# A change to a kernel

A Trainium2 kernel in Tile. Each change is traced through the code before it is run; then its result is given, and at the end why.

## The inputs

From the reference program:

~~~python
kernel_name = 'mk_conv_preact_d4_conv_nchw128_c5f77c'
~~~

The reference program's inputs, by name, type and shape:

~~~text
x: float32 [8, 128, 56, 56]
L0_conv_W_qkv: float32 [128, 384]
L0_conv_b_qkv: float32 [384]
L0_conv_lepe_w: float32 [128, 1, 3, 3]
L0_conv_lepe_b: float32 [128]
L0_conv_W_o: float32 [128, 128]
L0_conv_b_o: float32 [128]
L1_conv_gamma: float32 [128]
L1_conv_beta: float32 [128]
L1_conv_w_in: float32 [256, 128]
L1_conv_b_in: float32 [256]
L1_conv_w_ih: float32 [512, 256]
L1_conv_b_ih: float32 [512]
L1_conv_w_hh: float32 [512, 512]
L1_conv_b_hh: float32 [512]
L1_conv_w_out: float32 [128, 512]
L1_conv_b_out: float32 [128]
L2_conv_w3: float32 [128, 128, 3, 3]
L2_conv_w1: float32 [128, 128]
L2_conv_b: float32 [128, 128]
L3_conv_w1: float32 [128, 128, 3, 3]
L3_conv_w2: float32 [128, 128, 3, 3]
L3_conv_gamma1: float32 [128]
L3_conv_beta1: float32 [128]
L3_conv_mean1: float32 [128]
L3_conv_var1: float32 [128]
L3_conv_gamma2: float32 [128]
L3_conv_beta2: float32 [128]
L3_conv_mean2: float32 [128]
L3_conv_var2: float32 [128]
~~~

## The kernel

This version passes the check below. Parts that the changes do not touch are left out, as marked.

~~~python
import itertools
from contextlib import ExitStack
import ml_dtypes
import numpy as np
import concourse.bass as bass
import concourse.tile as tile
from concourse import mybir
from concourse._compat import with_exitstack
F32 = mybir.dt.float32
I32 = mybir.dt.int32
BF16 = mybir.dt.bfloat16
U32 = mybir.dt.uint32
# ... lines 13 to 15 left out
PSUM = bass.MemoryType.PSUM
P = 128
B = 8
HW = 56
NPX = HW * HW
NW = 7
WS = 8
NWIN = NW * NW
WPX = WS * WS
BLK = NW * WPX
NBLK = NPX // BLK
TOPK = 4
QSCALE = 128.0 ** -0.5
RIN, RH = 256, 512
KI, KH = RIN // P, RH // P
PW = HW + 2
EPS = 1e-5
NCH = 17
TC = 186
LEAD = NCH * TC - NPX
WARM = 56
CL = P // 4
# ... lines 38 to 40 left out
def conv_stack_kernel(ctx: ExitStack, tc: tile.TileContext, a: dict, out: bass.AP):
    nc = tc.nc
    const = ctx.enter_context(tc.tile_pool(name="const", bufs=1))
    xpool = ctx.enter_context(tc.tile_pool(name="x", bufs=1))
    small = ctx.enter_context(tc.tile_pool(name="small", bufs=2))
    dram = ctx.enter_context(tc.tile_pool(name="dram", bufs=1, space=bass.MemoryType.DRAM))
    X = xpool.tile([P, B, NPX], F32, name="X")
    xkeep = dram.tile([B, P, NPX], F32, name="xkeep")
    def load_const(name, shape, pool=None):
        t = (pool or const).tile(shape, F32, name=f"c_{name}", tag=f"c_{name}")
        nc.scalar.dma_start(t, a[name])
        return t
    def load_x(b, lo, hi, engine):
        cols = slice(lo * BLK, hi * BLK)
        engine.dma_start(X[:, b, cols], a["x"][b][:, cols])
    for lo, hi in ((0, 2), (2, 4), (4, 6), (6, 7)):
# ... lines 57 to 63 stand in the diff
    nc.vector.memset(eps, EPS)
    def inv_std(var, n, name):
        sd = small.tile([P, n], F32, name=f"sd_{name}", tag=f"sd{n}")
        nc.scalar.activation(sd, var, AF.Sqrt, bias=eps)
        r = small.tile([P, n], F32, name=f"r_{name}", tag=f"r{n}")
        nc.vector.reciprocal(r, sd)
        return sd, r
    def channel_stats(b, mv, name):
        st = small.tile([P, NBLK, 6], F32, name=f"st_{name}", tag="st")
        for i in range(NBLK):
            nc.vector.bn_stats(st[:, i, :], X[:, b, i * BLK : (i + 1) * BLK])
        nc.vector.bn_aggr(mv, st.rearrange("p i s -> p (i s)"))
    def group_stats(mean, var, n, psum, tag, name):
        pm = psum.tile([P, n], F32, name=f"pm_{name}", tag=tag)
        nc.tensor.matmul(pm, gavg, mean, start=True, stop=True)
        gm = small.tile([P, n], F32, name=f"gm_{name}", tag=f"gm{n}")
        nc.vector.tensor_copy(gm, pm)
        d = small.tile([P, n], F32, name=f"d_{name}", tag=f"d{n}")
        nc.vector.tensor_sub(d, mean, gm)
        e = small.tile([P, n], F32, name=f"e_{name}", tag=f"e{n}")
        nc.vector.tensor_mul(e, d, d)
        nc.vector.tensor_add(e, e, var)
        pv = psum.tile([P, n], F32, name=f"pv_{name}", tag=tag)
        nc.tensor.matmul(pv, gavg, e, start=True, stop=True)
        return gm, d, pv
    def group_norm(b, psum, tag, name, mv=None):
        if mv is None:
            mv = small.tile([P, 2], F32, name=f"mv_{name}", tag="mv")
            channel_stats(b, mv, name)
        gm, _, pv = group_stats(mv[:, 0:1], mv[:, 1:2], 1, psum, tag, name)
        _, r = inv_std(pv, 1, name)
        return gm, r
    keep = ctx.enter_context(tc.tile_pool(name="keep", bufs=1))
    broken = keep.tile([1, 1], I32, name="broken")
    bg = keep.tile([P, KH], F32, name="bg")
    held = keep.tile([P, KH * (NCH - 1) * B // 16], F32, name="held")
    between = ExitStack()
    samp = between.enter_context(tc.tile_pool(name="samp", bufs=2))
    with ExitStack() as l0:
        c0 = l0.enter_context(tc.tile_pool(name="c0", bufs=1))
        strip = l0.enter_context(tc.tile_pool(name="strip", bufs=2))
        win = l0.enter_context(tc.tile_pool(name="win", bufs=2))
        ps_s = l0.enter_context(tc.tile_pool(name="ps_s", bufs=1, space=PSUM))
        ps_t = l0.enter_context(tc.tile_pool(name="ps_t", bufs=1, space=PSUM))
        def load(name, shape, src, engine, dtype=F32):
# ... lines 109 to 115 left out
        for lo, hi in ((0, 4), (4, 7)):
# ... lines 117 to 127 left out
        RING = 6
        ring = c0.tile([P, 4 * RING + 1, P], F32, name="ring", tag="ring")
# ... lines 130 to 145 left out
        qs, ks, selrs, v3s, lepes, os_, st1, norms = {}, {}, {}, {}, {}, {}, {}, {}
# ... lines 147 to 151 left out
        def psum(shape, name, dtype=F32):
            pool, tag = begun[-1] if begun else next(banks)
            return pool.tile(shape, dtype, name=name, tag=tag)
        def store(wait, engine, dst, src):
# ... lines 156 to 159 left out
        def measure(b):
            st = norms[b] = {}
            mv = small.tile([P, 2], F32, name=f"mv0_{b}", tag="mv0", bufs=3)
            stt = small.tile([P, NBLK, 6], F32, name=f"st0_{b}", tag="st0", bufs=3)
            def stats(i):
                nc.vector.bn_stats(stt[:, i, :], X[:, b, i * BLK : (i + 1) * BLK])
                if i == NBLK - 1:
                    nc.vector.bn_aggr(mv, stt.rearrange("p i s -> p (i s)"))
            def mean_mm():
                st["pm"] = psum([P, 1], f"pm0_{b}")
                nc.tensor.matmul(st["pm"], gavg, mv[:, 0:1], start=True, stop=True)
            def mean_end():
                st["gm"] = small.tile([P, 1], F32, name=f"gm0_{b}", tag="gm0", bufs=4)
                nc.vector.tensor_copy(st["gm"], st["pm"])
                d = small.tile([P, 1], F32, name=f"d0_{b}", tag="d0")
                nc.vector.tensor_sub(d, mv[:, 0:1], st["gm"])
                st["e"] = small.tile([P, 1], F32, name=f"e0_{b}", tag="e0")
                nc.vector.tensor_mul(st["e"], d, d)
                nc.vector.tensor_add(st["e"], st["e"], mv[:, 1:2])
            def var_mm():
                st["pv"] = psum([P, 1], f"pv0_{b}")
                nc.tensor.matmul(st["pv"], gavg, st["e"], start=True, stop=True)
            def first_root():
                sd = small.tile([P, 1], F32, name="sd0", tag="sd1")
# ... lines 184 to 191 left out
                nc.vector.tensor_scalar(v, st["pv"], EPS, None, ALU.add)
# ... lines 193 to 201 left out
        def preparation(b):
            st = norms.pop(b)
            xm = samp.tile([P, NWIN], F32, name=f"xm_{b}", tag="xm", bufs=1)
            first = samp.tile([P, NWIN, WPX], F32, name="vp_first", tag="kT") if b == 0 else None
            kT = samp.tile([P, NWIN, WPX], F32, name=f"kT_{b}", tag="kT")
            ks[b] = kT
            def normalise(i, scalar=False):
                dst = xw[:, i * NW : (i + 1) * NW, :].rearrange("p j (u v) -> p j u v", v=WS)
                src = X[:, b, i * BLK : (i + 1) * BLK].rearrange("p (u j v) -> p j u v", u=WS, v=WS)
# ... lines 211 to 213 left out
                    nc.vector.tensor_scalar(dst, src, st["gm"], st["r"], ALU.subtract, ALU.mult)
# ... lines 215 to 217 left out
            def normal(i):
                normalise(i)
                sums(i)
# ... lines 221 to 351 left out
                nc.vector.scalar_tensor_tensor(X[:, b, cols], st["py"], bo, X[:, b, cols], ALU.add, ALU.add)
# ... lines 353 to 361 left out
        ET = mybir.EngineType
        known = {}
        landed = [tc.alloc_semaphore(f"landed{k}") for k in range(RING)]
# ... lines 365 to 395 left out
        def fetch(p, last=None):
            for W, t in itertools.product((2 * p, 2 * p + 1), range(TOPK)):
# ... lines 398 to 408 left out
                dma.then_inc(landed[W % RING], 16)
                tc.no_tile_sem_insts.add(dma.ins.name)
# ... lines 411 to 463 left out
        def values(p):
            s_ = pairs[p]
            flat = ring.rearrange("p s c -> p (s c)")
            for W in (2 * p, 2 * p + 1):
                nc.tensor.wait_ge(landed[W % RING], 16 * (TOPK - W % 2) * (W // RING + 1))
            po = s_["po"] = psum([P, 2, 2, WPX], f"po_{p}")
            for o in range(2):
                for h in range(2):
                    for c in range(2):
                        for g in range(4):
# ... lines 474 to 478 left out
                            tc.declare_no_dep(mm.ins, group=f"rows{2 * p + o}", reason="waits on landed")
# ... lines 480 to 482 left out
            t = s_["turned"] = win.tile([P, 2, 4, CL], F32, name=f"turned_{p}", tag="turned", bufs=1)
# ... lines 484 to 516 left out
        def job(ready, due, get, scalar=False, size=ONE, name=None, behind=()):
# ... lines 518 to 523 left out
        order.enter_context(tc.manual_schedule(engines={ET.PE, ET.Activation, ET.DVE, ET.Pool}))
        def warm(n, cols):
            t = psum([P, cols], "warm")
            zeros = vrow[0].rearrange("p u v -> p (u v)")
            for _ in range(n):
                nc.tensor.matmul(t, zeros[:, :P], zeros[:, :cols], start=True, stop=True)
# ... lines 530 to 532 left out
        stats, mean, var = made[measure, 0] = measure(0)
# ... lines 534 to 540 left out
        _, keys, image, pixels, means, route, normalise, sums = made[preparation, 0] = preparation(0)
# ... lines 542 to 630 left out
        for lo, hi, n, f in sorted(loose, key=lambda t: t[0]):
# ... lines 632 to 652 left out
        at = 2 + KI
# ... lines 654 to 670 left out
        def rest():
# ... lines 672 to 715 left out
    def warm(n, psum, tag):
        t = psum.tile([P, P], F32, name="warm", tag=tag)
        for _ in range(n):
            nc.tensor.matmul(t, gavg, gavg, start=True, stop=True)
    with ExitStack() as l1:
        c1 = l1.enter_context(tc.tile_pool(name="c1", bufs=1))
        pre = ExitStack()
        ps_1 = pre.enter_context(tc.tile_pool(name="ps_1", bufs=1, space=PSUM))
        whh, wih, win_t, wout = weights
        at = np.cumsum([0] + [n for _, n in VECTORS])
        gamma, beta, bin_, bih, bhh, bout = (vecs[:, lo:hi] for lo, hi in zip(at, at[1:]))
        borders = pre.enter_context(ExitStack())
        borders.enter_context(tc.manual_schedule(engines={mybir.EngineType.PE}))
# ... lines 729 to 735 left out
        gm, d, pv = group_stats(mean, var, B, ps_1, "pa", "l1")
        warm(14, ps_1, "pa")
        sd, r = inv_std(pv, B, "l1")
# ... lines 739 to 753 left out
        nc.vector.tensor_scalar(vb, vb, 1.0 / B, None, ALU.mult)
        sdb, rb = inv_std(vb, 1, "l1b")
        nc.scalar.activation(root, sdb, AF.Tanh)
        nc.vector.tensor_mul(rb, rb, gamma)
        scl = keep.tile([P, B], F32, name="scl")
        nc.vector.tensor_scalar(scl, r, rb, None, ALU.mult)
        pre.close()
        fast = ExitStack()
        row = fast.enter_context(tc.tile_pool(name="row", bufs=2))
        ps_r = fast.enter_context(tc.tile_pool(name="ps_r", bufs=1, space=PSUM))
        ps_a = fast.enter_context(tc.tile_pool(name="ps_a", bufs=1, space=PSUM))
        NC = NCH * B
        blocks = wih.rearrange("p k (f i c) -> p k i f c", i=2, c=P)
        mixed = c1.tile([P, 4, KH // 2, P], F32, name="mixed")
        nc.gpsimd.tensor_tensor(mixed[:, 0], blocks[:, 0, 1], blocks[:, 1, 1], ALU.add)
        nc.gpsimd.tensor_tensor(mixed[:, 1], mixed[:, 0], blocks[:, 0, 0], ALU.subtract)
        nc.gpsimd.tensor_tensor(mixed[:, 2], blocks[:, 0, 0], blocks[:, 0, 1], ALU.subtract)
        nc.gpsimd.tensor_tensor(mixed[:, 3], blocks[:, 1, 0], mixed[:, 1], ALU.subtract)
        def pieces(t):
            c = 0 if t >= LEAD else 1
            at = c * TC + t - LEAD
# ... lines 775 to 786 stand in the diff
        def known(s):
            return s - TC if s >= TC else None
        seam = row.tile([P, KH, NCH - 1, B], F32, name="seam", bufs=1)
        def centred(s):
            xn = row.tile([P, 2, NCH, B], F32, name=f"xn_{s}", tag="xn")
            for t in range(2):
                c, src = pieces(pixel(s) + t)
                if c:
                    nc.gpsimd.memset(xn[:, t, :c], 0.0)
                nc.gpsimd.tensor_tensor(
                    xn[:, t, c:], src,
                    ctr.rearrange("p (o b) -> p o b", o=1).broadcast_to((P, NCH - c, B)), ALU.subtract,
                )
                nc.gpsimd.tensor_tensor(
                    xn[:, t, c:], xn[:, t, c:],
                    scl.rearrange("p (o b) -> p o b", o=1).broadcast_to((P, NCH - c, B)), ALU.mult,
                )
            return xn
        def shrunk(s, xn):
            inp = row.tile([P, KI, 2, NC], F32, name=f"inp_{s}", tag="inp")
# ... lines 807 to 836 left out
        def gathered(s, f, q, g):
            (p1, p2, p6), (p7, p5, p3), p4 = (q[0][:, k] for k in range(3)), (q[1][:, k] for k in range(3)), q[2][:, 0]
            lo, hi = bg[:, 2 * f : 2 * f + 1], bg[:, 2 * f + 1 : 2 * f + 2]
# ... lines 840 to 848 left out
        def gates(s):
            return [row.tile([P, KH, NC], F32, name=f"g_{s + t}", tag="g", bufs=6) for t in range(2)]
# ... lines 851 to 854 left out
        def step(s, g, prev, hs):
            ps = [ps_r.tile([P, 2, NC], F32, name=f"ps_{s}_{f}", tag=f"ps{f}") for f in range(2)]
            def mm(f, ks):
# ... lines 858 to 865 left out
            def end(f, n):
                v = row.tile([P, 2, NC], F32, name=f"v_{s}_{f}", tag=f"v{f}")
                for i in range(0, 2, n):
                    to = hs[f][:, s % 2, i : i + n].rearrange("p k c b -> p k (c b)")
# ... lines 870 to 873 left out
                    nc.scalar.activation(to, x, AF.Tanh)
            if prev:
                for f in range(2):
                    mm(f, (0, 1))
            for f in range(2):
                if prev:
                    mm(f, (2, 3))
                end(f, 2 if f or known(s) is None else 1)
        def outputs(s, hs):
            po = ps_a.tile([P, 2, NCH, B], F32, name=f"po_{s}", tag="po")
            def part(ks):
                for k in ks:
                    nc.tensor.matmul(po, wout[:, k, :], hs[k // 2][:, :, k % 2], start=(k == 0), stop=(k == KH - 1))
            def end():
                part((2, 3))
                for t in range(2):
                    c, dst = pieces(pixel(s) + t)
                    nc.vector.scalar_tensor_tensor(dst, po[:, t, c:], bout, dst, ALU.add, ALU.add)
            return [lambda: part((0, 1)), end]
        with tc.manual_schedule(engines={ET.PE, ET.Activation, ET.DVE, ET.Pool}):
# ... lines 894 to 900 stand in the diff
            d, g = differences(0, inp), gates(0)
            gathered(0, 0, products(0, 0, inp, d), g)
            for s in range(0, END, 2):
                hs = [row.tile([P, 2, 2, NCH, B], F32, name=f"hs{f}_{s}", tag=f"hs{f}", bufs=3) for f in range(2)]
                more = s + 2 < FRESH
                if s >= FRESH:
# ... lines 907 to 921 left out
                if todo:
                    todo.pop(0)()
                if more:
                    gathered(s + 2, 0, products(s + 2, 0, inp, d), nxt)
                step(s + 1, g[1], hs, hs)
                if pixel(s) + 2 == LEAD and s >= WARM:
# ... lines 928 to 937 stand in the diff
                if s >= WARM:
                    todo = outputs(s, hs)
                if s + 2 == WARM:
                    first = [row.tile([P, 2, 2, NCH, B], F32, name=f"first{f}", tag=f"hs{f}", bufs=3) for f in range(2)]
                    for f in range(2):
                        nc.vector.tensor_copy(first[f][:, 1, :, 1:, :], hs[f][:, 1, :, : NCH - 1, :])
                        nc.gpsimd.memset(first[f][:, 1, :, 0, :], 0.0)
                        nc.gpsimd.tensor_copy(seam[:, 2 * f : 2 * f + 2], hs[f][:, 1, :, : NCH - 1, :])
# ... lines 946 to 955 stand in the diff
        nc.gpsimd.tensor_mul(seam, seam, seam)
        nc.gpsimd.tensor_scalar(seam, seam, SEAM * SEAM, None, ALU.is_le)
        part = seam.rearrange("p k c b -> p (k c b)")
        while part.shape[1] > held.shape[1]:
            half = part.shape[1] // 2
            out_ = part[:, :half] if half > held.shape[1] else held
            nc.gpsimd.tensor_tensor(out_, part[:, :half], part[:, half:], ALU.mult)
            part = out_
        nc.scalar.activation(root, prev[1][:, 1, 1, 0, 0:1], AF.Sqrt, bias=eps, scale=0.0)
        fast.close()
    between.close()
    def convolutions(held=None):
# ... lines 968 to 974 stand in the diff
                    nc.gpsimd.memset(p[:, 0:PW:PW - 1, :], 0.0)
                    nc.gpsimd.memset(p[:, :, 0:PW:PW - 1], 0.0)
                else:
                    nc.gpsimd.memset(p[:, :, 0:PW:PW - 1, :], 0.0)
                return p
# ... lines 980 to 994 stand in the diff
            bnv = few.tile([P, 2, 4], F32, name="bnv")
            for k in range(2):
                for v, n in enumerate(("gamma", "beta", "mean", "var")):
                    nc.sync.dma_start(
                        bnv[:, k, v : v + 1], a[f"L3_conv_{n}{k + 1}"].rearrange("(p o) -> p o", o=1)
# ... lines 1000 to 1073 stand in the diff
                nc.vector.scalar_tensor_tensor(
                    X[:, b, cols], pcs.pop(n).rearrange("p u v -> p (u v)"), bsum, X[:, b, cols], ALU.add, ALU.add
                )
            def transformed(name):
                w = pool2.tile([P, 9, P], F32, name=f"t_{name}", tag="t")
                nc.sync.dma_start(w, a[name])
                u = c2.tile([P, 3, 6, P], F32, name=f"u_{name}", tag=f"u_{name}")
# ... lines 1081 to 1083 left out
                def first():
                    dve.tensor_scalar(at[:, 0], g[:, 0], 0.25, None, ALU.mult)
                    dve.tensor_copy(at[:, 5], g[:, 2])
                return u, [
                    first,
# ... lines 1089 to 1091 left out
                    lambda: dve.scalar_tensor_tensor(at[:, 4], g[:, 2], 4.0, g[:, 0], ALU.mult, ALU.add),
                    lambda: dve.scalar_tensor_tensor(at[:, 3], g[:, 1], 2.0, at[:, 4], ALU.mult, ALU.add),
# ... lines 1094 to 1097 left out
            def batch_norms():
                for k, (sc, sh) in enumerate(bn):
                    ga, be, me, va = (bnv[:, k, v : v + 1] for v in range(4))
                    sd = few.tile([P, 1], F32, name=f"sdb{k}", tag="sdb")
# ... lines 1102 to 1117 left out
            mv3 = few.tile([P, B, 2], F32, name="mv3", bufs=1)
            st3 = few.tile([P, NBLK, 6], F32, name="st3", bufs=1)
            def stats3(b, i):
                nc.vector.bn_stats(st3[:, i, :], X[:, b, i * BLK : (i + 1) * BLK])
                if i == NBLK - 1:
                    nc.vector.bn_aggr(mv3[:, b, :], st3.rearrange("p i s -> p (i s)"))
# ... lines 1124 to 1127 left out
            def scales(gm, sd, lo, hi):
                r, off = rs[:, lo:hi], offs[:, lo:hi]
                nc.vector.reciprocal(r, sd)
                nc.vector.tensor_tensor(off, gm, r, ALU.mult)
                nc.vector.tensor_scalar(off, off, -1.0, None, ALU.mult)
                nc.vector.tensor_scalar(shs[:, lo:hi], off, bn[1][1], None, ALU.add)
# ... lines 1134 to 1138 left out
            def six(dst, src, func, bias, scale):
                rows = lambda t: t.rearrange("p k (r t) -> p k r t", t=H4)
                nc.scalar.activation(dst[:, 1:5], src, func, bias=bias, scale=scale)
                to, of = rows(dst), rows(src)
                nc.scalar.activation(to[:, 0, :, 1:], of[:, 3, :, : H4 - 1], func, bias=bias, scale=scale)
                nc.scalar.activation(to[:, 5, :, : H4 - 1], of[:, 0, :, 1:], func, bias=bias, scale=scale)
            def part3(k):
                return parts3[k % 2][:, :, : (CUT[k + 1] - CUT[k]) * H4]
            def normal3(b, k):
                cols = slice((CUT[k] - 1) * HW, (CUT[k + 1] - 1) * HW)
                six(part3(k), X[:, b, cols].rearrange("p (x k) -> p k x", k=4), AF.Identity,
# ... lines 1150 to 1211 stand in the diff
                    if (b, i) == (1, 4):
                        batch_norms()
                    if i == 0 and b in (1, 3):
                        weights.append(transformed(f"w{(b + 1) // 2}c_t"))
                    if 1 <= b <= 4 and i >= 3:
                        for f in weights[-1][1][i - 3 + 4 * ((b - 1) % 2) :][:1]:
                            f()
            (ua, _), (ub, _) = weights
            p2.close()
            c3 = l2.enter_context(tc.tile_pool(name="c3", bufs=1))
            blk = l2.enter_context(tc.tile_pool(name="blk", bufs=2))
            ps_w = l2.enter_context(tc.tile_pool(name="ps_w", bufs=6, space=PSUM))
            va = padded(c3, "va", [P, 6, PW, H4])
            vb = padded(c3, "vb", [P, 6, PW, H4])
            edges = []
            for i in range(2):
# ... lines 1228 to 1230 left out
                edges.append(e)
# ... lines 1232 to 1252 left out
            def products(u, v, i, name):
                pc = []
                for pair in ((1, 3), (2, 4), (0, 5)):
                    bank = ps_w.tile([P, 2, 256], F32, name=f"{name}_{pair[0]}", tag="pw")[:, :, : RB * H4]
# ... lines 1257 to 1282 left out
            class Rest:
                def mean_mm(self):
                    self.pm = ps_g.tile([P, B - 1], F32, name="pm_rest", tag="pg")
                    nc.tensor.matmul(self.pm, gavg, mv3[:, 1:, 0], start=True, stop=True)
                def mean_end(self):
                    self.gm, self.e = (few.tile([P, B - 1], F32, name=f"{k}_rest", bufs=1) for k in "ge")
                    nc.vector.tensor_copy(self.gm, self.pm)
                    nc.vector.tensor_sub(self.e, mv3[:, 1:, 0], self.gm)
                    nc.vector.tensor_mul(self.e, self.e, self.e)
                    nc.vector.tensor_add(self.e, self.e, mv3[:, 1:, 1])
                def var_mm(self):
                    self.pv = ps_g.tile([P, B - 1], F32, name="pv_rest", tag="pg")
                    nc.tensor.matmul(self.pv, gavg, self.e, start=True, stop=True)
                def root(self):
                    sd = few.tile([P, B - 1], F32, name="sd_rest", bufs=1)
                    nc.scalar.activation(sd, self.pv, AF.Sqrt, bias=eps)
                    scales(self.gm, sd, 1, B)
# ... lines 1300 to 1306 left out
            def block(u, v, i, name, small=lambda: None, first=None):
# ... lines 1308 to 1311 left out
                if first:
                    settle(middle)
                    settle(waiting)
                    first()
# ... lines 1316 to 1318 left out
            def layer3(b, begin):
                more, rest = b + 1 < B, Rest()
                for i in range(NB):
                    name = f"pc3a_{b}_{i}"
                    small = {2: rest.mean_mm, 3: rest.var_mm}.get(i) if b == 0 else None
                    y = block(ua, va, i, name, small or (lambda: None), begin.get(i))
                    def relu(i=i, y=y, name=name):
                        mid = edges[i % 2]
                        six(mid, y, AF.Relu, bn[0][1], bn[0][0])
                        outer, inner, ends = column_sums(vb, 1 + i * RB, mid, name)
                        outer()
                        middle.append(inner)
# ... lines 1331 to 1337 stand in the diff
                        if i == 3:
                            behind.append(rest.root)
                for i in range(NB):
                    name = f"pc3b_{b}_{i}"
                    y = block(ub, vb, i, name)
                    def affine(i=i, y=y, name=name):
                        u = blk.tile([P, RB * H4, 4], F32, name=f"u_{name}", tag="u")
                        flat, cols = u.rearrange("p x k -> p (x k)"), slice(i * RB * HW, (i + 1) * RB * HW)
                        n = 1 if more or i + 1 < NB else 2
                        def part(h):
                            x = slice(h * (RB * H4 // n), (h + 1) * (RB * H4 // n))
                            nc.scalar.activation(
                                u[:, x], y[:, :, x].rearrange("p k x -> p x k"), AF.Identity,
                                bias=shs[:, b : b + 1], scale=bn[1][0],
                            )
                        def residual(h):
                            w = flat.shape[1] // n
                            f, x = flat[:, h * w : (h + 1) * w], X[:, b, cols][:, h * w : (h + 1) * w]
                            nc.vector.scalar_tensor_tensor(f, x, rs[:, b : b + 1], f, ALU.mult, ALU.add)
                            nc.vector.scalar_tensor_tensor(f, f, 0.0, x, ALU.max, ALU.add)
                            (nc.sync, nc.scalar)[h].dma_start(out[b][:, cols][:, h * w : (h + 1) * w], f)
                        for h in range(n):
                            part(h)
                            waiting.append(lambda h=h: residual(h))
                        if more:
# ... lines 1363 to 1365 left out
                            waiting.extend((inner, ends))
                    behind.append(affine)
            with ExitStack() as order:
                if held is not None:
                    order.enter_context(tc.manual_schedule(engines={ET.PE, ET.Activation, ET.DVE, ET.Pool}))
                for k in range(2):
                    outer, inner, ends = into_va("begin", k, nc.vector, True)
# ... lines 1373 to 1379 stand in the diff
                for fs in (behind, middle, waiting):
                    settle(fs)
    convolutions(held)
    flag = nc.values_load(broken[0:1, 0:1], min_val=0, max_val=1,
                          skip_runtime_bounds_check_because="the result of a comparison")
    with tc.If(flag > 0):
        for b in range(B):
            nc.sync.dma_start(X[:, b, :], xkeep[b])
        with ExitStack() as l1:
            c1 = l1.enter_context(tc.tile_pool(name="c1b", bufs=1))
            sequential_rnn(tc, a, X, c1, *rnn_weights(nc, c1, a), bine, bg, bout, ctr, scl)
# ... lines 1391 to 1401 left out
def sequential_rnn(tc, a, X, c1, win_t, wih, whh, wout, bine, bg, bout, ctr, scl):
    nc = tc.nc
    with ExitStack() as st:
        seq = st.enter_context(tc.tile_pool(name="seq", bufs=1))
        row = st.enter_context(tc.tile_pool(name="seqrow", bufs=2))
# ... lines 1407 to 1410 left out
def _sequential_rnn(tc, a, X, c1, row, ps_r, ps_h, ps_a, win_t, wih, whh, wout, bine, bg, bout, ctr, scl):
# ... lines 1412 to 1421 left out
    RB = HW * B
# ... lines 1423 to 1459 left out
    def outputs(off, h):
        u = next(uid)
        state = {}
        def mm(k):
# ... lines 1464 to 1472 left out
    def recur(i, between):
# ... lines 1474 to 1476 left out
        for t in range(HW):
            src, at = (hs[i], t - 1) if t else (hs[1 - i], HW - 1)
# ... lines 1479 to 1485 left out
            for f in range(2):
                part = row.tile([P, RH // 2], F32, name=f"part_{u}_{t}_{f}", tag=f"part{f}")
# ... lines 1488 to 1494 left out
            while todo and (len(between) - len(todo)) * every <= t:
# ... lines 1496 to 1498 left out
    def row_pair(off, last):
        recur(0, gate_inputs(off + HW, xg[1]))
        recur(1, outputs(off, hs[0]) + ([] if last else gate_inputs(off + 2 * HW, xg[0])))
        for step in outputs(off + HW, hs[1]):
# ... lines 1503 to 1505 left out
    npair = HW // 2
    with tc.For_i(0, npair - 1, 1) as i:
        row_pair(i * (2 * HW), False)
    row_pair((npair - 1) * 2 * HW, True)
ORDER = np.arange(P).reshape(CL, 4).T.reshape(P)
def _layouts(inputs):
    g = {k: np.asarray(v) for k, v in inputs.items()}
    ch = np.arange(P)
# ... lines 1514 to 1519 stand in the diff
        g["L0_conv_lepe_w"].reshape(4, CL, 3, 3).transpose(1, 3, 2, 0)
    )
    a = {
        "x": g["x"][:, ORDER].reshape(B, P, NPX),
        "lepe_d": lepe.reshape(3 * CL, 3, 4, CL),
        "w_in_t": g["L1_conv_w_in"].T[ORDER],
# ... lines 1526 to 1532 stand in the diff
        "ident": np.eye(P, dtype=ml_dtypes.bfloat16),
        "gavg": (ORDER[:, None] // 4 == ORDER[None, :] // 4).astype(one) / one(4),
        "hmask": (ch[:, None] // 16 % 2 == np.arange(2)[None, :]).astype(one),
        "hsum": (ch[:, None] % 32 == np.arange(B)[None, :]).astype(one),
        "m1": (~same).astype(one),
    }
    for name in ("b_qkv", "lepe_b"):
# ... lines 1540 to 1551 left out
    return {k: np.ascontiguousarray(v) for k, v in a.items()}
# ... lines 1553 to 1566 left out
~~~

## The check

Each version is built for the chip and then run in the instruction-level simulator with its race detector on. The run must end, and the outputs must be finite and agree with the reference within bounds. A version can fail by a data race, a semaphore race, a deadlock, NaN or inf, wrong values, a read of memory that it has not written, or a refusal by the build. The simulator fills memory that was never written with NaN and refuses most reads of bytes that still belong to an earlier tile. Tile gives a tile its slot at its first write; tiles of one tag take their slots in the order in which the code first writes them, while other ready work may be reordered; a deadlock over slots is found when the kernel is built.

## Change 1, to the kernel above

~~~diff
--- before.py
+++ after.py
@@ -57,7 +57,7 @@
         load_x(0, lo, hi, nc.sync)
     gavg = load_const("gavg", [P, P])
     mv1 = const.tile([P, B, 2], F32, name="mv1")
-    st2 = const.tile([P, 8, 6], F32, name="st2")
+    st2 = const.tile([P, B, 8, 6], F32, name="st2")
     root = const.tile([P, 1], F32, name="root")
     vecs = const.tile([P, 14], F32, name="vecs")
     eps = const.tile([P, 1], F32, name="eps")
@@ -775,12 +775,15 @@
             return c, X[:, :, at : at + (NCH - 1 - c) * TC + 1 : TC].rearrange("p b c -> p c b")
         CHUNK = 32
         cuts = list(range(0, TC, CHUNK)) + [TC]
-        own_, rest = X[:, 0, : TC - LEAD], X[:, 0, TC - LEAD :].rearrange("p (c t) -> p c t", t=TC)
-        tiles = [rest[:, :, lo:hi] for lo, hi in zip(cuts, cuts[1:])]
-        tiles.insert(-1, own_[:, : cuts[-2] - LEAD])
-        tiles.append(own_[:, cuts[-2] - LEAD :])
-        def stats(j):
-            nc.vector.bn_stats(st2[:, j, :], tiles[j])
+        SPANS = len(cuts) + 1
+        def stats(b, j):
+            own_, rest = X[:, b, : TC - LEAD], X[:, b, TC - LEAD :].rearrange("p (c t) -> p c t", t=TC)
+            if j in (SPANS - 3, SPANS - 1):
+                part = own_[:, : cuts[-2] - LEAD] if j == SPANS - 3 else own_[:, cuts[-2] - LEAD :]
+            else:
+                k = j - (j == SPANS - 2)
+                part = rest[:, :, cuts[k] : cuts[k + 1]]
+            nc.vector.bn_stats(st2[:, b, j, :], part)
         kept = dram.tile([WARM, P, KH, NCH, B], F32, name="kept")
         def pixel(s):
             return TC - WARM + s if s < WARM else s - WARM
@@ -894,7 +897,7 @@
             END = WARM + TC
             FRESH = TC
             prev, todo = None, []
-            done = cuts[1:-1]
+            done, known_ = cuts[1:-1], []
             xn = centred(0)
             inp = shrunk(0, xn)
             xn = centred(2)
@@ -928,10 +931,12 @@
                     for f in range(2):
                         nc.gpsimd.memset(hs[f][:, 1, :, 0, :], 0.0)
                 if done and s >= WARM and pixel(s) > done[0] + 1:
-                    stats(len(cuts) - 2 - len(done))
-                    if len(done) == 1:
-                        stats(len(cuts) - 2)
+                    spans = [len(cuts) - 2 - len(done)] + [SPANS - 3] * (len(done) == 1)
+                    known_.extend((b, j) for b in range(B) for j in spans)
                     done.pop(0)
+                for b, j in known_[: 1 if len(done) else 2]:
+                    stats(b, j)
+                del known_[: 1 if len(done) else 2]
                 prev = hs
                 if more:
                     g = nxt
@@ -946,10 +951,9 @@
                     prev = first
             for part in todo:
                 part()
-            assert not done and len(tiles) <= 8
-            for j in range(len(tiles) - 2, len(tiles)):
-                stats(j)
-        known = st2[:, : len(tiles), :]
+            assert not done and not known_ and SPANS == 8
+            for j in range(SPANS - 2, SPANS):
+                stats(0, j)
         for f in range(2):
             part = seam[:, 2 * f : 2 * f + 2]
             nc.gpsimd.tensor_sub(part, prev[f][:, 1, :, : NCH - 1, :], part)
@@ -968,7 +972,7 @@
         with ExitStack() as l2:
             c2 = l2.enter_context(tc.tile_pool(name="c2", bufs=1))
             few = l2.enter_context(tc.tile_pool(name="few", bufs=2))
-            ps_g = l2.enter_context(tc.tile_pool(name="ps_g", bufs=2, space=PSUM))
+            ps_g = l2.enter_context(tc.tile_pool(name="ps_g", bufs=1, space=PSUM))
             def padded(pool, name, shape):
                 p = pool.tile(shape, F32, name=name, tag=name)
                 if len(shape) == 3:
@@ -980,15 +984,14 @@
             pad3 = padded(c2, "pad3", [P, PW, PW])
             p2 = ExitStack()
             pool2 = p2.enter_context(tc.tile_pool(name="pool2", bufs=1))
-            ps_c = p2.enter_context(tc.tile_pool(name="ps_c", bufs=4, space=PSUM))
+            ps_c = p2.enter_context(tc.tile_pool(name="ps_c", bufs=7, space=PSUM))
+            turned = [padded(pool2, f"turned{j}", [P, PW, PW]) for j in range(3)]
             pads = [pad3, padded(pool2, "pad2", [P, PW, PW])]
-            g3 = pool2.tile([3 * CL, 4, PW * PW], F32, name="g3")
-            w3 = pool2.tile([3 * CL, 3, 4, CL], F32, name="w3")
+            w1, m1, wm = (pool2.tile([P, P], F32, name=n) for n in ("w1", "m1", "wm"))
+            for t, n in ((w1, "w1_t"), (m1, "m1"), (wm, "w3_m")):
+                nc.sync.dma_start(t, a[n])
+            w3 = pool2.tile([P, 2, 4, CL], F32, name="w3")
             nc.sync.dma_start(w3, a["w3_c"])
-            w1 = pool2.tile([P, P], F32, name="w1")
-            nc.sync.dma_start(w1, a["w1_t"])
-            m1 = pool2.tile([P, P], F32, name="m1")
-            nc.sync.dma_start(m1, a["m1"])
             bmat = pool2.tile([P, P], F32, name="bmat")
             nc.sync.dma_start(bmat, a["L2_conv_b"])
             bsum = few.tile([P, 1], F32, name="bsum")
@@ -1000,74 +1003,120 @@
                     )
             bns = few.tile([P, 2, 2], F32, name="bns")
             bn = [(bns[:, k, 0:1], bns[:, k, 1:2]) for k in range(2)]
-            rows3 = g3.rearrange("p r (u v) -> p r u v", v=PW)
-            CH = (0, 10, 18, 34, 50, PW)
-            class Norm:
-                def __init__(self, b, name, st=None):
-                    self.b, self.name = b, name
-                    self.mv = few.tile([P, 2], F32, name=f"mv_{name}", tag="mv2", bufs=3)
-                    self.st = few.tile([P, NBLK, 6], F32, name=f"st_{name}", tag="st2") if st is None else st
-                    self.known = st is not None
-                def stats(self, i):
-                    if not self.known:
-                        nc.vector.bn_stats(self.st[:, i, :], X[:, self.b, i * BLK : (i + 1) * BLK])
-                    if i == NBLK - 1:
-                        nc.vector.bn_aggr(self.mv, self.st.rearrange("p i s -> p (i s)"))
+            gm2, rs2, of2 = (few.tile([P, B], F32, name=n, bufs=1) for n in ("gm2", "rs2", "of2"))
+            class Groups:
+                def __init__(self, mv, gm, name):
+                    self.mv, self.gm, self.name, self.n = mv, gm, name, mv.shape[1]
+                def small(self, kind):
+                    return few.tile([P, self.n], F32, name=f"{kind}_{self.name}", tag=f"{kind}_{self.name}", bufs=1)
                 def mean_mm(self):
-                    self.pm = ps_g.tile([P, 1], F32, name=f"pm_{self.name}", tag="pg")
-                    nc.tensor.matmul(self.pm, gavg, self.mv[:, 0:1], start=True, stop=True)
+                    self.pm = ps_g.tile([P, self.n], F32, name=f"pm_{self.name}", tag="pg")
+                    nc.tensor.matmul(self.pm, gavg, self.mv[:, :, 0], start=True, stop=True)
                 def mean_end(self):
-                    self.gm = few.tile([P, 1], F32, name=f"gm_{self.name}", tag="gm2")
                     nc.vector.tensor_copy(self.gm, self.pm)
-                    self.e = few.tile([P, 1], F32, name=f"e_{self.name}", tag="e2")
-                    nc.vector.tensor_sub(self.e, self.mv[:, 0:1], self.gm)
+                    self.e = self.small("e")
+                    nc.vector.tensor_sub(self.e, self.mv[:, :, 0], self.gm)
                     nc.vector.tensor_mul(self.e, self.e, self.e)
-                    nc.vector.tensor_add(self.e, self.e, self.mv[:, 1:2])
+                    nc.vector.tensor_add(self.e, self.e, self.mv[:, :, 1])
                 def var_mm(self):
-                    self.pv = ps_g.tile([P, 1], F32, name=f"pv_{self.name}", tag="pg")
+                    self.pv = ps_g.tile([P, self.n], F32, name=f"pv_{self.name}", tag="pg")
                     nc.tensor.matmul(self.pv, gavg, self.e, start=True, stop=True)
                 def root(self):
-                    self.sd = few.tile([P, 1], F32, name=f"sd_{self.name}", tag="sd2")
+                    self.sd = self.small("sd")
                     nc.scalar.activation(self.sd, self.pv, AF.Sqrt, bias=eps)
+            class Norms(Groups):
+                def __init__(self, lo, hi):
+                    self.lo, self.hi = lo, hi
+                    mv = few.tile([P, hi - lo, 2], F32, name=f"mv_l2_{lo}", tag=f"mv_l2_{lo}", bufs=1)
+                    super().__init__(mv, gm2[:, lo:hi], f"l2_{lo}")
+                def stats(self, b):
+                    if held is None:
+                        st = few.tile([P, NBLK, 6], F32, name=f"st_l2_{b}", tag="st2")
+                        for i in range(NBLK):
+                            nc.vector.bn_stats(st[:, i, :], X[:, b, i * BLK : (i + 1) * BLK])
+                    else:
+                        st = st2[:, b]
+                        for j in range(SPANS - 2, SPANS) if b else ():
+                            stats(b, j)
+                    nc.vector.bn_aggr(self.mv[:, b - self.lo], st.rearrange("p i s -> p (i s)"))
                 def invert(self):
-                    self.r = few.tile([P, 1], F32, name=f"r_{self.name}", tag="r2")
-                    nc.vector.reciprocal(self.r, self.sd)
-                def normal(self, cs):
-                    if cs[0] == 0:
-                        self.invert()
-                    lo, hi = max(CH[cs[0]], 1), min(CH[cs[-1] + 1], PW - 1)
-                    nc.vector.tensor_scalar(
-                        pads[self.b % 2][:, lo:hi, 1 : 1 + HW],
-                        X[:, self.b, (lo - 1) * HW : (hi - 1) * HW].rearrange("p (u v) -> p u v", v=HW),
-                        self.gm, self.r, ALU.subtract, ALU.mult,
-                    )
-            def spread(b, c):
-                flat = pads[b % 2].rearrange("p u v -> p (u v)")
-                lo, hi = CH[c] * PW, CH[c + 1] * PW
-                for r in range(4):
-                    for k in range(3):
-                        n = hi - lo - k
-                        dst = g3[k * CL : (k + 1) * CL, r, lo : lo + n]
-                        src = flat[r * CL : (r + 1) * CL, lo + k : lo + k + n]
-                        if r == k:
-                            nc.scalar.copy(dst, src)
-                        else:
-                            (nc.sync, nc.gpsimd)[(r + k) % 2].dma_start(dst, src)
+                    at = slice(self.lo, self.hi)
+                    nc.vector.reciprocal(rs2[:, at], self.sd)
+                    nc.vector.scalar_tensor_tensor(of2[:, at], self.gm, -1.0, rs2[:, at], ALU.mult, ALU.mult)
+            CHUNKS = ((0, 18), (18, 34), (34, 50), (50, PW))
+            BEGIN = ((0, 10), (10, 18), *CHUNKS[1:])
+            def inside(b, rows):
+                lo, hi = max(rows[0], 1), min(rows[1], PW - 1)
+                return lo, hi, X[:, b, (lo - 1) * HW : (hi - 1) * HW].rearrange("p (u v) -> p u v", v=HW)
+            def plain(b, rows, scalar=True):
+                lo, hi, x = inside(b, rows)
+                dst = pads[b % 2][:, lo:hi, 1 : 1 + HW]
+                if scalar:
+                    nc.scalar.activation(dst, x, AF.Identity, bias=of2[:, b : b + 1], scale=rs2[:, b : b + 1])
+                else:
+                    nc.vector.tensor_scalar(dst, x, gm2[:, b : b + 1], rs2[:, b : b + 1], ALU.subtract, ALU.mult)
+            def swapped(b, rows, h):
+                lo, hi, x = inside(b, rows)
+                to, of = slice(64 * h, 64 * h + 64), slice(64 - 64 * h, 128 - 64 * h)
+                nc.scalar.activation(
+                    turned[1][to, lo:hi, 1 : 1 + HW], x[of], AF.Identity,
+                    bias=of2[of, b : b + 1], scale=rs2[of, b : b + 1],
+                )
+            def shifted2(b, rows, k, direct=False):
+                lo, hi, x = inside(b, rows)
+                for j in (0, 2):
+                    c = (k + 1 + j) % 4
+                    to, of = slice(k * CL, (k + 1) * CL), slice(c * CL, (c + 1) * CL)
+                    if direct:
+                        nc.vector.tensor_scalar(
+                            turned[j][to, lo:hi, 1 : 1 + HW], x[of],
+                            gm2[of, b : b + 1], rs2[of, b : b + 1], ALU.subtract, ALU.mult,
+                        )
+                    else:
+                        (nc.sync, nc.gpsimd)[j // 2].dma_start(
+                            turned[j][to, rows[0] : rows[1], :], pads[b % 2][of, rows[0] : rows[1], :]
+                        )
             pcs = {}
-            def within(n):
-                i = n % NBLK
-                pcs[n] = ps_c.tile([P, WS, HW], F32, name=f"pc2_{n}", tag="pc")
-                for dy in range(3):
-                    for r in range(4):
-                        nc.tensor.matmul(
-                            pcs[n][r * CL : (r + 1) * CL], w3[:, dy, r, :],
-                            rows3[:, r, i * WS + dy : i * WS + dy + WS, :HW], start=(dy == 0), stop=False,
-                        )
-            def between(n):
-                b, i = divmod(n, NBLK)
-                nc.tensor.matmul(
-                    pcs[n], w1, pads[b % 2][:, 1 + i * WS : 1 + (i + 1) * WS, 1 : 1 + HW], start=False, stop=True
-                )
+            RING = [(y, x) for y in range(3) for x in range(3) if (y, x) != (1, 1)]
+            ROWS, LAG, passed = 4, 5, {}
+            mark = few.tile([1, 1], F32, name="mark", bufs=1)
+            DONE = [(LAG * k + 2) // 3 for k in range(ROWS)]
+            def after(late, early):
+                tc.add_manual_dep(
+                    late, early.name,
+                    mybir.DependencyInfo(mybir.DependencyClass.Sync, mybir.DependencyReason.DATA),
+                    reason="row tiles share a bank",
+                )
+            def taps(t):
+                for s in range(3 * t, 3 * t + 3):
+                    left = False
+                    for k in range(ROWS):
+                        n, part = divmod(s - LAG * k, 3)
+                        if not 0 <= n < B * NBLK:
+                            continue
+                        b, i = divmod(n, NBLK)
+                        if part == k == 0:
+                            pcs[n] = ps_c.tile([P, WS, HW], F32, name=f"pc2_{n}", tag="pc")
+                        own = slice(k * CL, (k + 1) * CL)
+                        for c in range(4):
+                            if part == 0:
+                                w, src, y, x = w1[own, c * CL : (c + 1) * CL], pads[b % 2], 1, 1
+                            else:
+                                w, (y, x) = w3[own, part - 1, c, :], RING[2 * k + part - 1]
+                                src = pads[b % 2] if c == k else turned[(c - k - 1) % 4]
+                            mm = nc.tensor.matmul(
+                                pcs[n][c * CL : (c + 1) * CL], w,
+                                src[own, i * WS + y : (i + 1) * WS + y, x : x + HW],
+                                start=(k == 0 and part == 0), stop=(k == ROWS - 1 and part == 2),
+                                skip_group_check=True,
+                            )
+                            if k and part == c == 0:
+                                after(mm.ins, passed[s - (LAG - 2)])
+                        left = left or (part == 2 and k < ROWS - 1)
+                    if left:
+                        token = nc.gpsimd.memset(mark, 0.0)
+                        after(token.ins, mm.ins)
+                        passed[s] = token.ins
             def add(n):
                 b, i = divmod(n, NBLK)
                 cols = slice(i * BLK, (i + 1) * BLK)
@@ -1150,62 +1199,85 @@
                     offs[:, b : b + 1], rs[:, b : b + 1])
             ET = mybir.EngineType
             weights, verdict = [], None
-            norms = [Norm(0, "l2_0", known if held is not None else None), Norm(1, "l2_1")]
+            first, second, others = Norms(0, 1), Norms(1, 2), Norms(2, B)
+            few3 = Groups(mv3[:, 0:1, :], few.tile([P, 1], F32, name="gm3", bufs=1), "l3_0")
+            LAST = B * NBLK - 4
             with ExitStack() as order:
                 if held is not None:
                     order.enter_context(tc.manual_schedule(engines={ET.PE, ET.Activation, ET.DVE, ET.Pool}))
-                for i in range(NBLK):
-                    norms[0].stats(i)
-                warm(8, ps_g, "pg")
-                norms[0].mean_mm()
-                norms[0].mean_end()
-                norms[0].var_mm()
-                warm(26, ps_g, "pg")
-                norms[1].stats(0)
-                norms[0].root()
-                for c in range(5):
-                    norms[0].normal([c])
-                    spread(0, c)
+                first.stats(0)
+                warm(8, ps_c, "pc")
+                first.mean_mm()
+                first.mean_end()
+                first.var_mm()
+                warm(26, ps_c, "pc")
                 nc.vector.tensor_mul(w1, w1, m1)
+                nc.vector.tensor_mul(m1, wm, m1)
+                nc.vector.tensor_sub(wm, wm, m1)
+                nc.vector.tensor_add(w1, w1, wm)
+                first.root()
+                first.invert()
+                for n, rows in enumerate(BEGIN):
+                    plain(0, rows, False)
+                    swapped(0, rows, 0)
+                    if n < 2:
+                        shifted2(0, rows, 0, True)
+                    swapped(0, rows, 1)
                 nc.vector.tensor_reduce(bsum, bmat, AX.X, ALU.add)
-                for i in range(1, NBLK):
-                    norms[1].stats(i)
-                for n in range(B * NBLK):
-                    b, i = divmod(n, NBLK)
-                    if i == 0 and b + 2 <= B:
-                        norms.append(Norm((b + 2) % B, f"l2_{b + 2}"))
-                    then = norms[b + 1]
-                    within(n)
-                    if i == 1:
-                        then.mean_mm()
-                        then.mean_end()
-                    if i == 2:
-                        then.var_mm()
-                        then.root()
-                    if n % 2:
-                        between(n - 1)
-                        between(n)
-                        add(n - 1)
+                starts = (0, 1, 2, 4, 6)
+                for _, n, k in sorted((3 * starts[n] + LAG * k, n, k) for n in range(5) for k in range(4)):
+                    if n > 1 or k:
+                        shifted2(0, BEGIN[n], k)
+                second.stats(1)
+                for t in range(B * NBLK + DONE[-1]):
+                    b, i = divmod(t, NBLK)
+                    taps(t)
+                    if t == 0:
+                        second.mean_mm()
+                        second.mean_end()
+                    if t == 1:
+                        second.var_mm()
+                        second.root()
+                        second.invert()
+                    if t < 6:
+                        others.stats(2 + t)
+                    if t == 6:
+                        others.mean_mm()
+                        others.mean_end()
+                    if t == 7:
+                        others.var_mm()
+                        others.root()
+                        others.invert()
+                    n = t - DONE[-1]
+                    if n >= 0:
                         add(n)
-                    if i == 3 and b + 1 < B:
-                        then.normal([0, 1])
-                        then.normal([2])
-                        then.normal([3, 4])
-                    if b + 1 == B and i == 2:
+                    if 0 < n <= LAST:
+                        stats3(*divmod(n - 1, NBLK))
+                    for to in (b, b + 1):
+                        if not 1 <= to < B:
+                            continue
+                        at = t - NBLK * (to - 1)
+                        if 2 <= at <= 5:
+                            plain(to, CHUNKS[at - 2])
+                        for rows, i0, free in zip(CHUNKS, (0, 2, 4, 6), (2, 4, 6, 6)):
+                            for h in range(2):
+                                if at == free + DONE[2 * h + 1]:
+                                    swapped(to, rows, h)
+                            if at - free in DONE:
+                                shifted2(to, rows, DONE.index(at - free))
+                    if (b, i) == (B - 2, 3):
+                        few3.mean_mm()
+                        few3.mean_end()
+                    if (b, i) == (B - 2, 4):
+                        few3.var_mm()
+                        few3.root()
+                        scales(few3.gm, few3.sd, 0, 1)
+                    if (b, i) == (B - 1, 3):
                         for part in parts3:
                             nc.gpsimd.memset(part[:, 0, 0 :: H4], 0.0)
                             nc.gpsimd.memset(part[:, 5, H4 - 1 :: H4], 0.0)
-                    if b + 1 == B and i == 3:
-                        scales(then.gm, then.sd, 0, 1)
-                    if b + 1 == B and i in (4, 5):
+                    if b == B - 1 and i in (4, 5):
                         normal3(0, i - 4)
-                    if b + 1 < B:
-                        for c in {3: (0, 1), 4: (2,), 6: (3, 4)}.get(i, ()):
-                            spread(b + 1, c)
-                    if b + 2 <= B:
-                        norms[b + 2].stats(i)
-                    if b >= 2 and n + 1 < B * NBLK:
-                        stats3(b - 1, i)
                     if held is not None and b == 1 and i in (3, 5):
                         verdict = verdict or judge()
                         verdict[i == 5]()
@@ -1331,7 +1403,7 @@
                         waiting.append(ends)
                     behind.append(relu)
                     if b == 0:
-                        for k in {0: range(4), 1: range(4, NBLK)}.get(i, ()):
+                        for k in {0: range(LAST % NBLK, NBLK)}.get(i, ()):
                             stats3(B - 1, k)
                         if i == 2:
                             rest.mean_end()
@@ -1373,7 +1445,6 @@
                     for f in (inner, outer, ends):
                         f()
                     normal3(0, k + 2)
-                stats3(B - 2, NBLK - 1)
                 begin = {k - 2: lambda k=k: [f() for f in into_va("begin", k)] for k in (2, 3)}
                 for b in range(B):
                     layer3(b, {} if b else begin)
@@ -1514,6 +1585,7 @@
     one = np.float32
     same = ORDER[:, None] % 4 == ORDER[None, :] % 4
     conv = lambda w: w[ORDER][:, ORDER].transpose(1, 2, 3, 0).reshape(P, 9, P)
+    ring = [n for n in range(9) if n != 4]
     w3 = conv(g["L2_conv_w3"]).reshape(4, CL, 3, 3, 4, CL)
     lepe = np.zeros((3, CL, 3, 4, CL), one)
     lepe[:, np.arange(CL), :, :, np.arange(CL)] = (
@@ -1526,7 +1598,9 @@
         "w_ih_t": g["L1_conv_w_ih"].T,
         "w_hh_t": g["L1_conv_w_hh"].T,
         "w_out_t": g["L1_conv_w_out"].T[:, ORDER],
-        "w3_c": np.stack([w3[r, :, :, :, r, :] for r in range(4)]).transpose(3, 1, 2, 0, 4).reshape(3 * CL, 3, 4, CL),
+        "w3_c": np.stack([w3[r, :, :, :, r, :] for r in range(4)]).reshape(4, CL, 9, CL)[:, :, ring]
+        .reshape(4, CL, 4, 2, CL).transpose(2, 1, 3, 0, 4).reshape(P, 2, 4, CL),
+        "w3_m": conv(g["L2_conv_w3"])[:, 4],
         "w1_t": g["L2_conv_w1"].T[ORDER][:, ORDER],
         "w1c_t": conv(g["L3_conv_w1"]),
         "w2c_t": conv(g["L3_conv_w2"]),
~~~

### Trace

1. The hunks, in order.
- `st2` grows to [P, 8, 8, 6].
- `stats(b, j)` takes a sample; `SPANS` is new.
- The queue `known_` spreads the `bn_stats` calls over the loop; the view `known` goes.
- `ps_g` drops to 1 slot; `ps_c` rises to 7.
- `g3` gives way to three `turned` tiles; `wm` is new; `w3` becomes [P, 2, 4, 32].
- `Groups`, `Norms`, `plain`, `swapped`, `shifted2` and `taps` replace `Norm`, `spread`, `within` and `between`; manual edges pass through `mark`.
- The layer 2 loop runs t = 0..60.
- The leftover `stats3` calls move.
- The layouts `w3_c` and `w3_m` change.

2. Spans. `cuts` is 0, 32, ..., 160, 186, so `SPANS` = 8 and `LEAD` = 26. Indices 0..4 are `rest` cuts, 5 is `own_[:134]`, 6 gives k = 5, and 7 is `own_[134:]`: the old list order. Each trigger queues 8 items, drained one per step over 16 steps. The last trigger, at pixel 162, queues 16 items with 12 steps left at 2 each, so the assert holds. Spans 6 and 7 come after the loop for sample 0 and inside `Norms.stats` for the others, before `bn_aggr` reads `st2[:, b]`.

3. Space and slots. PSUM holds 1 + 7 = 8 banks, later 1 + 6. `DONE` = [0, 2, 4, 5]. Block n starts at t = n and `add(n)` runs at t = n + 5, so six `pc` tiles are live in seven slots. Each `pg` tile is read (`mean_end`, `root`) before the next one is written; `warm` moved to `pc`. The body of `judge` is left out. In SBUF, `g3` took 53,824 bytes per partition and `turned` takes 40,368.

4. Do two row tiles meet in one bank? At step s row tile k works on `divmod(s - 5k, 3)`; values 5 apart give different n, hence different live tiles. Row tile k starts block n at s = 3n + 5k; tile k − 1 finished it at 3n + 5k − 3, which is `s - (LAG - 2)`. For n = 0, k = 1: s = 5 waits on `passed[2]`, set because part 2 ran with k = 0. For n = 55, k = 3: s = 180 waits on `passed[177]`, where k = 2 has part 2. The token follows the last matmul of its step with a Sync edge. The Trainium skill page "TensorE: Matmul & The Clock Gate" states that matmuls start and end in program order, so that edge covers the earlier matmuls, and c = 1..3 follow the waiting c = 0. The hand-over is closed by `after(mm.ins, passed[...])`.

5. Accumulation bits. `start` is set for k = 0, part 0, once per c. By the Trainium skill page "PSUM — Partial Sum Buffer" such a matmul clears only the quadrants that it writes, so the four starts leave each other alone. Weights and source both start at partition 32k and outputs at 32c, all legal tile positions.

6. Arithmetic. `w3_c` has axes (k, in, part, r, out), so `w3[own, part - 1, c]` is tap `ring[2k + part - 1]` of group c, and `RING` lists the same eight taps row by row. `shifted2` puts group (k + 1 + j) % 4 on quadrant k of `turned[j]`; `taps` picks j = (c − k − 1) % 4, the inverse. `swapped` puts group k + 2 on quadrant k of `turned[1]`. For the centre, `m1` is `~same`; the four vector lines leave `w1*m1 + wm*same`, both laid out (in, out). All nine taps and the 1×1 term appear once.

7. Is `turned` overwritten too early or filled too late? Block i reads rows 8i..8i+9. Row tile k reads `turned` from t = n + (0, 2, 3, 5)[k] to n + `DONE[k]`. Writes come after `taps(t)`.
- Rows 0..17: last old reader block 2, written at 2 + `DONE[k]`, first new read at 7 plus the offset.
- Rows 18..33: old block 4, written at 4 + `DONE[k]`, new block 2 from 9.
- Rows 34..49: old block 6, written at 6 + `DONE[k]`, new block 4 from 11.
- Rows 50..57: written at 6 + `DONE[k]`, new block 6 from 13.
`swapped` with h = 0 writes at 4, 6, 8, 8 against reads at 7, 9, 11, 13; h = 1 writes at 7, 9, 11, 11 against 10, 12, 14, 16. `at` covers 0..13 for every `to` in 1..7. Every write lies between its readers.

8. `pads` and `X`. `plain(to)` writes its chunks at `at` = 2, 3, 4, 5; sample `to` − 2 last reads them at 0, 2, 4, 4, the tie falling in the preceding `taps`. `shifted2` first reads them at 2, 4, 6, 6, after `plain`. `add` first changes `X[:, to]` at `at` = 12, and the last `swapped` read is at 11. `rs2` for sample 1 exists at t = 1 and is used at t = 2; for samples 2..7 at t = 7, used from t = 9.

9. Sample 0. `BEGIN` covers rows 0..57; k = 0 of the first two chunks is written directly and all other pairs go by DMA. The borders of `turned` come from `padded`. `swapped` and the direct `shifted2` shift by whole quadrants, with scalars on the input's partitions. On a partition shift in an activation the Trainium skill does not say; this stays a residual risk.

10. Layer 3 preparation. `LAST` = 52: `stats3` covers blocks 0..51 one trip after their `add`, and `range(3, 7)` finishes sample 7 before `rest.mean_mm` at i = 2. `mv3[:, 0]` exists at t = 12, `few3` runs at t = 45 and 46, `batch_norms` at t = 11. The definition of `parts3` is left out. After its memsets at t = 52, `pad3` is still read at t = 53, rows 49..57, by k = 3 of block 48.

11. Cycles. Under the manual schedule every token waits on an earlier matmul, every waiting matmul on an earlier token, and the GpSimd DMAs on earlier writers and readers. All edges point backward in program order, which admits no cycle.

12. Weighing. No printed line yields a fault. The riskiest new access is the write of four row tiles into one `pc` bank, closed by `after(mm.ins, passed[s - (LAG - 2)])` together with `after(token.ins, mm.ins)`. The open points are the shifted activation and the left-out `parts3` and `judge`. The version is expected to pass.

Verdict before the run: it passes the check (chance of passing: 75 in 100).

### Result

The version passed the check. It also gave the right result on a Trainium2 chip.

## Why change 1 passed

A near version failed with a data race:

~~~text
PsumBankConflict: PSUM bank conflict (core 0): PE WRITE(pc2_0_47104) and the earlier PE WRITE(pc2_0_47104) both use PSUM bank 2, partitions 0-31, and nothing orders them: the earlier instruction is PE instruction #20264 and engine PE is only synchronized with PE instructions through #20229. PSUM collision: two Tensor Engine matmuls from different row tiles (stationary operands at SBUF partitions 0 and 32, tiling mode 32x32) write the same PSUM bank quadrant (partitions 0-31 and 0-31) without ordering. The PE array runs different row tiles of one tiling mode concurrently; on trn2 this is NRT error 1004 (PSUM_COLLISION) at 4 or more fp32 columns per matmul and silently wrong sums at 1-2 column [cut]
~~~

From that version to this one (the hunks that bear on the fault; 6 others are left out):

~~~diff
--- before.py
+++ after.py
@@ -1079,9 +1079,18 @@
             pcs = {}
             RING = [(y, x) for y in range(3) for x in range(3) if (y, x) != (1, 1)]
-            ROWS = 4
+            ROWS, LAG, passed = 4, 5, {}
+            mark = few.tile([1, 1], F32, name="mark", bufs=1)
+            DONE = [(LAG * k + 2) // 3 for k in range(ROWS)]
+            def after(late, early):
+                tc.add_manual_dep(
+                    late, early.name,
+                    mybir.DependencyInfo(mybir.DependencyClass.Sync, mybir.DependencyReason.DATA),
+                    reason="row tiles share a bank",
+                )
             def taps(t):
-                for part in range(3):
+                for s in range(3 * t, 3 * t + 3):
+                    left = False
                     for k in range(ROWS):
-                        n = t - k
+                        n, part = divmod(s - LAG * k, 3)
                         if not 0 <= n < B * NBLK:
                             continue
@@ -1096,5 +1105,5 @@
                                 w, (y, x) = w3[own, part - 1, c, :], RING[2 * k + part - 1]
                                 src = pads[b % 2] if c == k else turned[(c - k - 1) % 4]
-                            nc.tensor.matmul(
+                            mm = nc.tensor.matmul(
                                 pcs[n][c * CL : (c + 1) * CL], w,
                                 src[own, i * WS + y : (i + 1) * WS + y, x : x + HW],
@@ -1102,4 +1111,11 @@
                                 skip_group_check=True,
                             )
+                            if k and part == c == 0:
+                                after(mm.ins, passed[s - (LAG - 2)])
+                        left = left or (part == 2 and k < ROWS - 1)
+                    if left:
+                        token = nc.gpsimd.memset(mark, 0.0)
+                        after(token.ins, mm.ins)
+                        passed[s] = token.ins
             def add(n):
                 b, i = divmod(n, NBLK)
~~~

The riskiest place is `taps`, where four row tiles (`own` at partitions 0, 32, 64, 96) accumulate into one `pcs[n]` bank. The rule is in the Trainium skill page "PSUM — Partial Sum Buffer" and in the message alike: different row tiles may not write one bank quadrant at once, and software must order them. Program order of matmuls does not keep them from overlapping.

In the near version, `n = t - k` started tile k on block n in the trip after tile k − 1 finished it, with no semaphore-carrying edge. The message names `pc2_0`, partitions 0-31 and stationary operands at partitions 0 and 32: block 0, c = 0, tiles k = 0 and k = 1.

The same matmul stands in this version. Tile k − 1 ends block n at s = 3n + 5k − 3. There `after(token.ins, mm.ins)` makes a GpSimd memset wait for the last matmul of that step, and `passed[s]` records it. Tile k starts at 3n + 5k, and `after(mm.ins, passed[s - (LAG - 2)])` makes its c = 0 matmul wait for that token; c = 1..3 follow it. Within one step, `divmod(s - LAG * k, 3)` gives each tile a different block and so a different bank.

The trace in hindsight. Step 4 decided it: it named the row-tile hand-over in the `pc` bank and both `after` edges, and its counts hold (s = 5 waits on `passed[2]`, s = 180 on `passed[177]`). Step 2 is loose in one count: 8 items drained one per step take 8 of the 16 steps between two triggers, not all 16, and its conclusion that the assert holds stands.

Steps 3 and 10 rested on left-out lines (`judge`, `parts3`), and step 9 left the partition shift in `swapped` open. The pass in the check settles the read of `pad3` at t = 53 after the memsets at t = 52, and any slot or cycle trouble from `judge`. The right result on the chip settles the shifted activation for these shapes.

To carry over. When a change splits a matmul into row tiles of one tiling mode that accumulate into one PSUM tile, check that each tile's first write to a bank quadrant comes after the previous tile's last write there, through a semaphore-carrying edge or an explicit drain, and that tiles issued together target different banks or quadrants.
